# A change to a kernel

A Trainium2 kernel in Tile for eight cores. Each change is traced through the code before it is run; then its result is given, and at the end why.

## The reference

~~~python
import numpy as np
import jax
import jax.numpy as jnp
def _softmax(x, axis=-1):
    return jax.nn.softmax(x, axis=axis)
def _gelu(x):
    return jax.nn.gelu(x, approximate=True)
def _silu(x):
    return jax.nn.silu(x)
def _sigmoid(x):
    return jax.nn.sigmoid(x)
def _layernorm(x, axis=-1, eps=1e-5):
    m = jnp.mean(x, axis=axis, keepdims=True)
    v = jnp.var(x, axis=axis, keepdims=True)
    return (x - m) / jnp.sqrt(v + eps)
def _scatter_add(tgt, idx, src, axis=0):
    return tgt.at[idx].add(src)
def _segment_sum(src, seg, n):
    return jax.ops.segment_sum(src, seg, n)
kernel_name = 'mk_conv_preact_d1_conv_nchw64_8447ec'
def setup_float32(seed: int = 0):
    np.random.seed(seed)
    _w = jnp.asarray
    def _rec_inputs():
        import jax
        import jax.numpy as jnp
        _gk = jax.random.key(0)
        x = -0.0009438 + 1 * jax.random.normal(jax.random.fold_in(_gk, 1), (2, 64, 96, 96), jnp.float32)
        return x
    x = _rec_inputs()
    def _L0_conv_setup():
        import jax, jax.numpy as jnp
        import numpy as np
        C = 64
        def conv1x1(x, w, b):
            return jnp.einsum('bchw,oc->bohw', x, w) + b[None, :, None, None]
        key = jax.random.key(0)
        ks = jax.random.split(key, 7)
        B, H, W = (2, 96, 96)
        s = 1.0 / np.sqrt(C)
        return {'frame': jax.random.normal(ks[0], (B, C, H, W), dtype=jnp.float32), 'theta_w': jax.random.uniform(ks[1], (C, C), jnp.float32, -s, s), 'theta_b': jax.random.uniform(ks[2], (C,), jnp.float32, -s, s), 'phi_w': jax.random.uniform(ks[3], (C, C), jnp.float32, -s, s), 'phi_b': jax.random.uniform(ks[4], (C,), jnp.float32, -s, s), 'W_w': jax.random.uniform(ks[5], (C, C), jnp.float32, -s, s), 'W_b': jax.random.uniform(ks[6], (C,), jnp.float32, -s, s)}
    _L0_conv_all = _L0_conv_setup()
    _L0_conv_in = {k: v for k, v in _L0_conv_all.items() if k in ('theta_w', 'theta_b', 'phi_w', 'phi_b', 'W_w', 'W_b', )}
    del _L0_conv_all
    return {
        "x": x,
        "L0_conv_theta_w": _L0_conv_in["theta_w"],
        "L0_conv_theta_b": _L0_conv_in["theta_b"],
        "L0_conv_phi_w": _L0_conv_in["phi_w"],
        "L0_conv_phi_b": _L0_conv_in["phi_b"],
        "L0_conv_W_w": _L0_conv_in["W_w"],
        "L0_conv_W_b": _L0_conv_in["W_b"],
    }
def reference_float32(x, L0_conv_theta_w, L0_conv_theta_b, L0_conv_phi_w, L0_conv_phi_b, L0_conv_W_w, L0_conv_W_b):
    import jax
    import jax.numpy as jnp
    def _L0_conv_ref(frame, theta_w, theta_b, phi_w, phi_b, W_w, W_b):
        import jax, jax.numpy as jnp
        import numpy as np
        C = 64
        def conv1x1(x, w, b):
            return jnp.einsum('bchw,oc->bohw', x, w) + b[None, :, None, None]
        B, Cc, H, Wd = frame.shape
        N = H * Wd
        x = conv1x1(frame, theta_w, theta_b).reshape(B, Cc, N).transpose(0, 2, 1)
        y = conv1x1(frame, phi_w, phi_b).reshape(B, Cc, N)
        scores = jnp.einsum('bnc,bcm->bnm', x, y)
        attn = jax.nn.softmax(scores, axis=1)
        z = jnp.einsum('bnm,bnc->bmc', attn.transpose(0, 2, 1).transpose(0, 2, 1), x)
        z = jnp.einsum('bnm,bmc->bnc', attn, x)
        z = z.transpose(0, 2, 1).reshape(B, Cc, H, Wd)
        return conv1x1(z, W_w, W_b)
    def _gn(v, G=32, eps=1e-5):
        B_, C_, H_, W_ = v.shape
        g = v.reshape(B_, G, C_ // G, H_, W_)
        m = jnp.mean(g, axis=(2, 3, 4), keepdims=True)
        s = jnp.var(g, axis=(2, 3, 4), keepdims=True)
        return ((g - m) / jnp.sqrt(s + eps)).reshape(v.shape)
    def _ln_c(v, eps=1e-6):
        m = jnp.mean(v, axis=1, keepdims=True)
        s = jnp.var(v, axis=1, keepdims=True)
        return (v - m) / jnp.sqrt(s + eps)
    def _ln_t(v, eps=1e-5):
        m = jnp.mean(v, axis=-1, keepdims=True)
        s = jnp.var(v, axis=-1, keepdims=True)
        return (v - m) / jnp.sqrt(s + eps)
    def _to_tokens(v):
        B_, C_, H_, W_ = v.shape
        return v.reshape(B_, C_, H_ * W_).transpose(0, 2, 1)
    def _from_tokens(t, like):
        B_, C_, H_, W_ = like.shape
        return t.transpose(0, 2, 1).reshape(B_, C_, H_, W_)
    x = x + _L0_conv_ref(_gn(x), L0_conv_theta_w, L0_conv_theta_b, L0_conv_phi_w, L0_conv_phi_b, L0_conv_W_w, L0_conv_W_b)
    return x
_drawn_inputs = setup_float32
def setup_float32(seed=0):
    import zlib
    import numpy as np
    out = dict(_drawn_inputs(seed))
    spreads = {}
    factors = {}
    for name, (base, spread) in spreads.items():
        noise = np.random.default_rng([zlib.crc32(name.encode()), seed]).standard_normal(out[name].shape)
        drawn = base * np.exp(spread * noise) if base else spread * noise
        out[name] = jnp.asarray(drawn.astype(out[name].dtype))
    for name, factor in factors.items():
        out[name] = (out[name] * factor).astype(out[name].dtype)
    return out
def setup_inputs():
    return {k: jnp.asarray(v).astype(jnp.bfloat16) for k, v in setup_float32(0).items()}
def reference(**inputs):
    out = reference_float32(**{k: v.astype(jnp.float32) for k, v in inputs.items()})
    return jax.tree.map(lambda v: v.astype(jnp.bfloat16), out)
~~~

## The kernel

This version passes the check below.

~~~python
from concourse import bass, mybir
FP32 = mybir.dt.float32
BF16 = mybir.dt.bfloat16
I32 = mybir.dt.int32
ACT = mybir.ActivationFunctionType
ALU = mybir.AluOpType
AX = mybir.AxisListType
PE = mybir.EngineType.PE
ACTE = mybir.EngineType.Activation
DVE = mybir.EngineType.DVE
POOL = mybir.EngineType.Pool
NB = 2
C = 64
N = 9216
HN = N // 2
NQ = N // 8
HQ = NQ // 2
ST = 8
NST = N // (128 * ST)
EPS = 1e-5
VLAG = 5
FLAG = 6
ALAG = 10
NE = 8
PIECES = [[(0, 0, 512, 0, 0, 0), (0, 512, 512, 1, 0, 1), (0, 1024, 128, 2, 0, 0), (1, 0, 128, 2, 128, 0)],
          [(1, 128, 512, 0, 0, 1), (1, 640, 512, 1, 0, 0)]]
SPAN = [(0, 1280), (1280, 2304)]
PIECES3 = [[(0, 0, 512, 0, 0, 0), (0, 512, 512, 1, 0, 1), (0, 1024, 128, 2, 0, 0)],
           [(1, 0, 512, 0, 0, 1), (1, 512, 512, 1, 0, 0)],
           [(1, 1024, 128, 0, 0, 0)]]
SPAN3 = [(0, 1152), (1152, 2176), (2176, 2304)]
def input_shard_spec():
    return {}
def kernel(tc, ins, outs):
    nc = tc.nc
    x = ins["x"]
    tw, tb = ins["L0_conv_theta_w"], ins["L0_conv_theta_b"]
    pw, pb = ins["L0_conv_phi_w"], ins["L0_conv_phi_b"]
    ww, wb = ins["L0_conv_W_w"], ins["L0_conv_W_b"]
    out = outs[0]
    xf = x.rearrange("b c h w -> b c (h w)")
    of = out.rearrange("b c h w -> b c (h w)")
    groups8 = [list(range(8))]
    with tc.sbuf_pool(name="const", bufs=1) as cp, \
         tc.sbuf_pool(name="small", bufs=3) as sp, \
         tc.sbuf_pool(name="ebuf", bufs=1) as ep, \
         tc.psum_pool(name="ps", bufs=1) as pp:
        def ctile(shape, dt, name):
            return cp.tile(shape, dt, name=name)
        xq = [ctile([128, HQ], BF16, f"xq{b}") for b in range(NB)]
        xd = [ctile([128, NQ], BF16, f"xd{b}") for b in range(NB)]
        xr = [ctile([128, HN], BF16, f"xr{b}") for b in range(NB)]
        wts = ctile([C, 3, C], BF16, "wts")
        bia = ctile([C, 2], BF16, "bia")
        wbb = ctile([128, 1], BF16, "wbb")
        pid = nc.sync.partition_id()
        no = nc.sync.snap(pid * NQ)
        no2 = nc.sync.snap(pid * NQ + HQ)
        def load_q(b):
            nc.sync.dma_start(out=xq[b][0:C, :], in_=xf[b, :, bass.ds(no, HQ)])
            nc.sync.dma_start(out=xq[b][C:128, :], in_=xf[b, :, bass.ds(no2, HQ)])
        def load_d(b):
            for h in range(2):
                nc.sync.dma_start(out=xd[b][h * C:(h + 1) * C, :], in_=xf[b, :, bass.ds(no, NQ)])
        def load_r(b, lo, hi):
            for h in range(2):
                nc.scalar.dma_start(out=xr[b][h * C:(h + 1) * C, lo:hi], in_=xf[b, :, h * HN + lo: h * HN + hi])
        load_q(0)
        load_r(0, 0, 512)
        load_d(0)
        nc.gpsimd.dma_start(out=wts[:, 0, :], in_=tw[:, :])
        nc.gpsimd.dma_start(out=wts[:, 1, :], in_=pw[:, :])
        nc.gpsimd.dma_start(out=bia[:, 1:2], in_=pb[:].rearrange("(c o) -> c o", o=1))
        nc.gpsimd.dma_start(out=wts[:, 2, :], in_=ww[:, :])
        nc.gpsimd.dma_start(out=bia[:, 0:1], in_=tb[:].rearrange("(c o) -> c o", o=1))
        for h in range(2):
            nc.gpsimd.dma_start(out=wbb[h * C:(h + 1) * C, :], in_=wb[:].rearrange("(c o) -> c o", o=1))
        ri = ctile([128, 128], I32, "ri")
        ci = ctile([128, 128], I32, "ci")
        rj = ctile([128, 128], I32, "rj")
        cj = ctile([128, 128], I32, "cj")
        eq = ctile([128, 128], FP32, "eq")
        gmat = ctile([128, 128], FP32, "gmat")
        cmat = ctile([128, 128], FP32, "cmat")
        bmask = ctile([128, 128], FP32, "bmask")
        idd = ctile([C, 2, C], BF16, "idd")
        half = ctile([128, 1], FP32, "half")
        tbb = ctile([128, 128], BF16, "tbb")
        wT8 = ctile([128, 8, C], BF16, "wT8")
        SB = [pp.tile([128, 3, 512], FP32, name="SA"), pp.tile([128, 2, 512], FP32, name="SB")]
        Z0 = pp.tile([128, 512], FP32, name="Z0")
        Z1t = pp.tile([128, HQ - 512], FP32, name="Z1")
        U = pp.tile([128, 512], FP32, name="U")
        V = U
        Z1 = Z1t[:]
        d_ = [dict() for _ in range(NB)]
        def stats_local(b):
            st = ctile([128, 2, 6], FP32, f"st{b}")
            for k in range(2):
                nc.vector.bn_stats(out=st[:, k, :], in_=xq[b][:, k * (HQ // 2):(k + 1) * (HQ // 2)])
            al = ctile([128, 8, 12], FP32, f"stall{b}")
            with tc.collective(replica_groups=groups8, shared_outs=[al[:]], sems=1) as cc:
                inc = cc.remote_dma_broadcast_einops(al[:], st[:].rearrange("p a b -> p (a b)"),
                                                     remote_sem=cc.sems[0], repeat="R p f -> S p R f")
                cc.wait_inc(cc.sems[0], inc, acquire=[al[:]])
            d_[b]["stall"] = al
        def stats_a(b):
            d = d_[b]
            mv = ctile([128, 2], FP32, f"mv{b}")
            nc.vector.bn_aggr(out=mv[:], in_=d["stall"][:].rearrange("p a b -> p (a b)"))
            nc.vector.scalar_tensor_tensor(out=mv[:, 1:2], in0=mv[:, 0:1], scalar=mv[:, 0:1],
                                           in1=mv[:, 1:2], op0=ALU.mult, op1=ALU.add)
            d["mv"] = mv
        def stats_b(b):
            nc.tensor.matmul(V[:, 0:2], lhsT=gmat[:], rhs=d_[b]["mv"][:], start=True, stop=True)
            nc.tensor.matmul(V[:, 2:3], lhsT=cmat[:], rhs=d_[b]["mv"][:, 0:1], start=True, stop=True)
        def stats_c(b):
            gs = ctile([128, 3], FP32, f"gs{b}")
            nc.vector.tensor_copy(out=gs[:], in_=V[:, 0:3])
            var = ctile([128, 1], FP32, f"var{b}")
            nc.vector.tensor_mul(var[:], gs[:, 0:1], gs[:, 0:1])
            nc.vector.tensor_sub(var[:], gs[:, 1:2], var[:])
            nc.vector.tensor_scalar(out=var[:], in0=var[:], scalar1=0.0, scalar2=EPS, op0=ALU.max, op1=ALU.add)
            rstd = ctile([128, 1], FP32, f"rstd{b}")
            nc.gpsimd.tensor_tensor(out=rstd[:], in0=var[:], in1=half[:], op=ALU.pow)
            d_[b].update(gs=gs, rstd=rstd, xc=ctile([128, NQ], BF16, f"xc{b}"))
        def center_m(b, lo, hi, eng):
            sl = xr[b][:, lo:hi]
            eng.tensor_scalar(out=sl, in0=sl, scalar1=d_[b]["gs"][:, 0:1], scalar2=None, op0=ALU.subtract)
        def center_n(b, lo, hi, eng):
            eng.tensor_scalar(out=d_[b]["xc"][:, lo:hi], in0=xd[b][:, lo:hi], scalar1=d_[b]["gs"][:, 2:3],
                              scalar2=None, op0=ALU.subtract)
        def scale_u(b):
            al = ctile([128, 2, 128], BF16, f"al{b}")
            nc.vector.tensor_scalar(out=al[:], in0=mt0[:], scalar1=d_[b]["rstd"][:], scalar2=None, op0=ALU.mult)
            d_[b].update(al=al, u=ctile([128, 2, HN], BF16, f"u{b}"))
        def scale_v(b):
            pr = ctile([128, 128], BF16, f"pr{b}")
            nc.vector.tensor_scalar(out=pr[:], in0=pt0[:], scalar1=d_[b]["rstd"][:], scalar2=None, op0=ALU.mult)
            d_[b]["pr"] = pr
        def u_both(b, lo, hi):
            d = d_[b]
            w = hi - lo
            for k in range(2):
                nc.tensor.matmul(U[:, k * w:(k + 1) * w], lhsT=d["al"][:, k, :], rhs=xr[b][:, lo:hi],
                                 start=True, stop=True)
            nc.vector.tensor_scalar(out=d["u"][:, :, lo:hi], in0=U[:, 0:2 * w].rearrange("p (k w) -> p k w", k=2),
                                    scalar1=cst[:], scalar2=d["rstd"][:], op0=ALU.add, op1=ALU.mult)
        def u_stage(b, s):
            d = d_[b]
            sl = slice(s * 512, (s + 1) * 512)
            nc.tensor.matmul(U[:], lhsT=d["al"][:, 0, :], rhs=xr[b][:, sl], start=True, stop=True)
            nc.vector.tensor_scalar(out=d["u"][:, 0, sl], in0=U[:], scalar1=cst[:], scalar2=d["rstd"][:],
                                    op0=ALU.add, op1=ALU.mult)
            for h in range(2):
                nc.sync.dma_start(out=d["u"][(1 - h) * C:(2 - h) * C, 1, sl], in_=d["u"][h * C:(h + 1) * C, 0, sl])
        def v_stage(b, s):
            nc.tensor.matmul(V[:], lhsT=tbb[:], rhs=wT8[:].rearrange("p a b -> p (a b)"), start=True, stop=False)
            for j in range(4):
                lo = s * 512 + j * 128
                nc.tensor.matmul(V[:, j * 128:(j + 1) * 128], lhsT=xr[b][:, lo:lo + 128], rhs=d_[b]["pr"][:],
                                 start=False, stop=(j == 3))
        free = list(range(NE))
        ebuf = {}
        extra = ctile([128, 4], FP32, "extra")
        sums = {}
        land = {}
        vts = {}
        def scores(b, s, t, acc):
            d = d_[b]
            pair = t // 2
            if t % 4 == 0:
                jb = free.pop(0)
                ebuf[b, s, t // 4] = (jb, ep.tile([128, 4, NQ], BF16, name=f"e{jb}"))
            if t == 0:
                sums[b, s] = sp.tile([128, ST], FP32, name="sums")
            e = ebuf[b, s, t // 4][1]
            ef = e[:].rearrange("p a b -> p (a b)")
            off = (pair % 2) * 2 * NQ
            col = (s * 4 + pair) * 128
            steps = [t % 2] if not acc else ([0] if t % 2 == 0 else [1, 2])
            for k in steps:
                sb = SB[k % 2]
                lo, hi = (SPAN3 if acc else SPAN)[k]
                for h, c0, w, bank, bc, r in (PIECES3 if acc else PIECES)[k]:
                    nc.tensor.matmul(sb[:, bank, bc:bc + w],
                                     lhsT=d["u"][r * C:(r + 1) * C, int(r != h), col:col + 128],
                                     rhs=d["xc"][r * C:(r + 1) * C, c0:c0 + w], start=True, stop=True)
                kw = {}
                if acc:
                    dst = sums[b, s][:, t:t + 1] if k < 2 else extra[:, pair:pair + 1]
                    kw = dict(accum_out=dst)
                nc.scalar.activation(out=ef[:, off + lo:off + hi],
                                     in_=sb[:].rearrange("p a b -> p (a b)")[:, 0:hi - lo], func=ACT.Exp, **kw)
            if acc and t % 2 == 1:
                nc.vector.tensor_add(sums[b, s][:, t:t + 1], sums[b, s][:, t:t + 1], extra[:, pair:pair + 1])
        def tree(b, s, q, levels, prev=None):
            prev = ebuf[b, s, q][1][:] if prev is None else prev
            for lv in levels:
                w = NQ >> (lv + 1)
                nxt = sp.tile([128, 4, w], BF16, name=f"tree{lv}", bufs=1)
                nc.vector.tensor_tensor(out=nxt[:], in0=prev[:, :, 0:w], in1=prev[:, :, w:2 * w], op=ALU.add)
                prev = nxt[:]
            if levels[-1] == 3:
                nc.vector.reduce_sum(out=sums[b, s][:, q * 4:q * 4 + 4], in_=prev, axis=AX.X)
            return prev
        def gather_sums(b, s):
            L = ctile([128, 8, ST], FP32, f"land{b}_{s}")
            with tc.collective(replica_groups=groups8, shared_outs=[L[:]], sems=1) as cc:
                inc = cc.remote_dma_broadcast_einops(L[:], sums[b, s][:], remote_sem=cc.sems[0],
                                                     repeat="R p f -> S p R f")
                cc.wait_inc(cc.sems[0], inc, acquire=[L[:]])
            land[b, s] = L
        def normalise(b, s):
            tot = sp.tile([128, ST], FP32, name="tot")
            nc.vector.reduce_sum(out=tot[:], in_=land[b, s][:].rearrange("p r t -> p t r"), axis=AX.X)
            rec = sp.tile([128, ST], FP32, name="rec")
            nc.vector.reciprocal(out=rec[:], in_=tot[:])
            vt = sp.tile([128, ST, C], BF16, name="vt")
            nc.vector.tensor_tensor(out=vt[:], in0=V[:].rearrange("p (t c) -> p t c", t=ST),
                                    in1=rec[:].unsqueeze(2).to_broadcast([128, ST, C]), op=ALU.mult)
            vts[b, s] = vt
        def av(b, s, t):
            first, last = (s == 0 and t == 0), (s == NST - 1 and t == ST - 1)
            jb, e = ebuf[b, s, t // 4]
            for zt, lo, hi in ((Z0[:], 0, 512), (Z1, 512, HQ)):
                for h in range(2):
                    nc.tensor.matmul(zt[h * C:(h + 1) * C, :], lhsT=vts[b, s][:, t, :],
                                     rhs=e[:, t % 4, h * HQ + lo:h * HQ + hi], start=first, stop=last)
            if t % 4 == 3:
                free.append(jb)
        mine = [ctile([128, HQ], BF16, f"mine{b}") for b in range(NB)]
        every = [ctile([128, 8, HQ], BF16, f"every{b}") for b in range(NB)]
        def evac(b):
            for zt, lo, hi in ((Z0[:], 0, 512), (Z1, 512, HQ)):
                nc.vector.scalar_tensor_tensor(out=mine[b][:, lo:hi], in0=zt, scalar=wbd[:], in1=xq[b][:, lo:hi],
                                               op0=ALU.add, op1=ALU.add)
        def deliver(b):
            with tc.collective(replica_groups=groups8, shared_outs=[every[b][:]], sems=1) as cc:
                inc = cc.remote_dma_broadcast_einops(every[b][:], mine[b][:], remote_sem=cc.sems[0],
                                                     repeat="R P F -> S P R F")
                cc.wait_inc(cc.sems[0], inc, acquire=[every[b][:]])
            for h in range(2):
                nc.sync.dma_start(
                    out=of[b].rearrange("c (r f) -> c r f", r=8)[:, :, h * HQ:(h + 1) * HQ],
                    in_=every[b][h * C:(h + 1) * C, :, :])
        with tc.manual_schedule(engines={PE, ACTE, DVE, POOL}):
            nc.gpsimd.iota(ri[:], [[0, 128]], base=0, channel_multiplier=1)
            nc.gpsimd.iota(ci[:], [[1, 128]], base=0, channel_multiplier=0)
            nc.scalar.preload_act_table(ACT.Exp)
            stats_local(0)
            nc.vector.memset(half[:], -0.5)
            nc.vector.tensor_scalar(out=rj[:], in0=ri[:], scalar1=63, scalar2=None, op0=ALU.bitwise_and)
            nc.vector.tensor_scalar(out=cj[:], in0=ci[:], scalar1=63, scalar2=None, op0=ALU.bitwise_and)
            nc.vector.tensor_tensor(out=eq[:], in0=rj[:], in1=cj[:], op=ALU.is_equal)
            nc.vector.tensor_scalar(out=cmat[:], in0=eq[:], scalar1=0.5, scalar2=None, op0=ALU.mult)
            nc.vector.tensor_scalar(out=rj[:], in0=rj[:], scalar1=1, scalar2=None, op0=ALU.logical_shift_right)
            nc.vector.tensor_scalar(out=cj[:], in0=cj[:], scalar1=1, scalar2=None, op0=ALU.logical_shift_right)
            nc.vector.tensor_tensor(out=eq[:], in0=rj[:], in1=cj[:], op=ALU.is_equal)
            nc.vector.tensor_scalar(out=gmat[:], in0=eq[:], scalar1=0.25, scalar2=None, op0=ALU.mult)
            nc.vector.tensor_tensor(out=idd[:, 0, :], in0=ri[0:C, 0:C], in1=ci[0:C, 0:C], op=ALU.is_equal)
            nc.vector.tensor_copy(out=idd[:, 1, :], in_=idd[:, 0, :])
            nc.vector.tensor_scalar(out=rj[:], in0=ri[:], scalar1=64, scalar2=None, op0=ALU.bitwise_and)
            nc.vector.tensor_scalar(out=cj[:], in0=ci[:], scalar1=64, scalar2=None, op0=ALU.bitwise_and)
            nc.vector.tensor_tensor(out=bmask[:], in0=rj[:], in1=cj[:], op=ALU.is_equal)
            nc.vector.memset(tbb[:], 0.0)
            nc.vector.memset(wT8[:], 0.0)
            mt0 = ctile([128, 2, 128], FP32, "mt0")
            pt0 = ctile([128, 128], FP32, "pt0")
            wtd = ctile([C, 2, 2, C], BF16, "wtd")
            cst = ctile([128, 1], FP32, "cst")
            wbd = ctile([128, 1], FP32, "wbd")
            nc.vector.tensor_copy(out=wtd[:, 0], in_=wts[:, 0, :].unsqueeze(1).to_broadcast([C, 2, C]))
            nc.vector.tensor_copy(out=wtd[:, 1], in_=wts[:, 1, :].unsqueeze(1).to_broadcast([C, 2, C]))
            thd = wtd[:, 0].rearrange("p a b -> p (a b)")
            phd = wtd[:, 1].rearrange("p a b -> p (a b)")
            nc.tensor.matmul(U[:, 0:128], lhsT=phd, rhs=thd, start=True, stop=True)
            nc.vector.tensor_tensor(out=mt0[:, 0, :], in0=U[:, 0:128], in1=bmask[:], op=ALU.mult)
            nc.vector.tensor_tensor(out=mt0[:, 1, :], in0=U[:, 0:128], in1=mt0[:, 0, :], op=ALU.subtract)
            nc.tensor.matmul(V[:, 0:1], lhsT=thd, rhs=bia[:, 1:2], start=True, stop=True)
            nc.vector.tensor_copy(out=cst[:], in_=V[:, 0:1])
            stats_a(0)
            stats_b(0)
            stats_c(0)
            center_m(0, 0, 512, nc.vector)
            center_n(0, 0, NQ, nc.vector)
            scale_u(0)
            u_both(0, 0, 128)
            load_r(0, 512, 2560)
            load_r(0, 2560, HN)
            load_q(1)
            load_d(1)
            def setup(slot):
                if slot == 0:
                    u_both(0, 128, 320)
                    u_both(0, 320, 512)
                    center_m(0, 512, 2560, nc.vector)
                    center_m(0, 2560, HN, nc.vector)
                elif slot == 1:
                    u_stage(0, 1)
                elif slot == 2:
                    nc.tensor.matmul(U[0:C, 0:128], lhsT=wts[:, 2, :], rhs=idd[:].rearrange("p a b -> p (a b)"),
                                     start=True, stop=True)
                    nc.vector.tensor_copy(
                        out=wT8[0:C].rearrange("p (a b) c -> p a (b c)", a=4),
                        in_=U[0:C, 0:128].unsqueeze(1).to_broadcast([C, 4, 128]))
                    nc.vector.tensor_copy(out=tbb[0:C, :], in_=bia[:, 0:1].to_broadcast([C, 128]))
                elif slot == 3:
                    nc.tensor.matmul(U[:, 0:128], lhsT=thd, rhs=wT8[0:C, 0:2, :].rearrange("p a b -> p (a b)"),
                                     start=True, stop=True)
                    nc.vector.tensor_tensor(out=pt0[:], in0=U[:, 0:128], in1=bmask[:], op=ALU.mult)
                    scale_v(0)
                    nc.vector.tensor_copy(out=wbd[:], in_=wbb[:])
                elif slot == 14:
                    stats_local(1)
                    load_r(1, 0, HN)
                elif slot == 20:
                    stats_a(1)
                elif slot == 23:
                    stats_b(1)
                elif slot == 24:
                    stats_c(1)
                elif slot == 30:
                    center_n(1, 0, HQ, nc.gpsimd)
                    center_n(1, HQ, NQ, nc.gpsimd)
                    scale_u(1)
                elif slot == 39:
                    scale_v(1)
                elif slot in (28, 29, 36, 37, 38, 44, 45, 46, 47):
                    k = (28, 29, 36, 37, 38, 44, 45, 46, 47).index(slot)
                    center_m(1, k * 512, (k + 1) * 512, nc.gpsimd)
            todo = []
            slot = 0
            def at(when, fn):
                todo.append((when, fn))
            def run():
                todo.sort(key=lambda e: e[0])
                due = [f for w, f in todo if w <= slot]
                todo[:] = [(w, f) for w, f in todo if w > slot]
                for f in due:
                    f()
            for b in range(NB):
                for s in range(NST):
                    lastst = b == NB - 1 and s == NST - 1
                    for t in range(ST):
                        acc = lastst and t >= 4
                        scores(b, s, t, acc)
                        setup(slot)
                        run()
                        if t == 1 and not (b == 0 and s == 0):
                            nb, ns = (b, s + 1) if s + 1 < NST else (b + 1, 0)
                            if nb < NB:
                                u_stage(nb, ns)
                        slot += 1
                        if t % 4 == 3 and not acc:
                            head = tree(b, s, t // 4, [0])
                            at(slot, lambda b=b, s=s, q=t // 4, p=head: tree(b, s, q, [1, 2, 3], p))
                    base = slot
                    at(base, lambda b=b, s=s: gather_sums(b, s))
                    at(base + VLAG, lambda b=b, s=s: v_stage(b, s))
                    at(base + FLAG, lambda b=b, s=s: normalise(b, s))
                    for t in range(ST):
                        at(base + ALAG + (t // 2) * 2, lambda b=b, s=s, t=t: av(b, s, t))
                    if s == NST - 1:
                        at(base + ALAG + ST - 2, lambda b=b: evac(b))
                        at(base + ALAG + ST - 1, lambda b=b: deliver(b))
            while todo:
                run()
                slot += 1
~~~

## The check

Each version is built for the chip and then run in the instruction-level simulator with its race detector on. The run must end, and the outputs must be finite and agree with the reference within bounds. A version can fail by a data race, a semaphore race, a deadlock, NaN or inf, wrong values, a read of memory that it has not written, or a refusal by the build. The simulator fills memory that was never written with NaN and refuses most reads of bytes that still belong to an earlier tile. Tile gives a tile its slot at its first write; tiles of one tag take their slots in the order in which the code first writes them, while other ready work may be reordered; a deadlock over slots is found when the kernel is built.

## Change 1, to the kernel above

~~~diff
--- before.py
+++ after.py
@@ -316,9 +316,9 @@
                     load_r(1, 0, HN)
                 elif slot == 20:
                     stats_a(1)
-                elif slot == 23:
+                elif slot == 25:
                     stats_b(1)
-                elif slot == 24:
+                elif slot == 26:
                     stats_c(1)
                 elif slot == 30:
                     center_n(1, 0, HQ, nc.gpsimd)
~~~

### Trace

1. The diff has one hunk with two lines.
   - `stats_b(1)` moves from slot 23 to slot 25. It runs two matmuls into `V[:, 0:2]` and `V[:, 2:3]`.
   - `stats_c(1)` moves from slot 24 to slot 26. It copies `V[:, 0:3]` into `gs1`, then makes `var1` and `rstd1`.
   - No shape, tag, pool or semaphore changes. The PSUM tile is `U`, because `V = U`.

2. Slot arithmetic: N = 9216 and ST = 8 give NST = 9216/1024 = 9. Batch 0 takes slots 0 to 71 and batch 1 takes 72 to 143. Within a slot the order is `scores`, `setup(slot)`, `run()`, then the `t == 1` block with `u_stage`. The `elif` chain has no other branch for 25 or 26, so both calls still run once.

3. Are the producers of `stats_b(1)` ready? `stats_a(1)` at slot 20 writes `mv1`, five slots before slot 25. `gmat` and `cmat` date from the prologue. This closes on those lines.

4. Are the consumers still later than slot 26? `center_m(1, 0, 512)` is at 28, `center_n` and `scale_u(1)` at 30, and `scale_v(1)` at 39. All read `gs1` or `rstd1` after 26, so no name is missing.

5. Who else writes the `U` bank? `v_stage` runs at base + 5, with base = 8(s+1): slots 13, 21, 29. `normalise` reads it at 14, 22, 30. Neither pair spans 25 or 26. The `tree`, `gather_sums` and `av` entries do not touch `U`.

6. `u_stage` runs under `if t == 1 and not (b == 0 and s == 0)`, so at slots 9, 17, 25, 33 and on. In the old placement, slots 23 and 24 have t = 7 and t = 0, with no `u_stage` between them. In the new placement slot 25 has s = 3, t = 1, so `u_stage(0, 4)` follows `stats_b(1)` in the same slot.

7. Does that call overwrite the statistics? It issues `nc.tensor.matmul(U[:], lhsT=d["al"][:, 0, :], rhs=xr[b][:, sl], start=True, stop=True)`, which covers all 512 columns on 128 partitions. With `start=True` the data is overwritten; the Trainium skill's PSUM page says a first matmul clears the written bits and overwrites. Columns 0 to 2 then hold products of batch 0 pixels 2048 to 2050.

8. Could this be a race instead? PE is scheduled manually in program order, and the Trainium skill's TensorE page says matmuls complete in program order. Tile tracks the accesses to the one tile `U`, so `stats_c`'s copy is ordered after `u_stage`'s matmul and after its vector read. The stale read is deterministic: `gs1[:, 0:3]` takes u products on every schedule.

9. Size of those values: weights are uniform within ±1/8, variance 1/192. An entry of `mt0` sums 64 products, standard deviation about 8/192 = 0.042. A `U` element sums 64 of these times normalised x, about 0.33. So gs[:,0] and gs[:,1] are roughly zero-mean of size 0.33.

10. `var = gs1 - gs0*gs0`, then `op0=ALU.max` with 0 and `op1=ALU.add` EPS. Over half the channels should have a negative difference and get var = 1e-5, so `rstd` is about 316. No NaN arises in the pow itself, since the base is positive.

11. Follow batch 1. `scale_u(1)` multiplies `mt0` rows by about 316. A raw `U` element becomes about 0.042 × 316 × sqrt(40) = 84, then `scalar2=d["rstd"]` multiplies by 316 again on those rows: about 26000. The score sums some 40 such channels times centred x of size 1: about 1.6e5, of either sign.

12. `nc.scalar.activation(..., func=ACT.Exp)` subtracts no maximum. fp32 exp overflows near 88, so from slot 72 a large share of the elements of `e` exceed the range and become inf. Row sums become inf, `rec` becomes 0, `vt` becomes 0, and `av` multiplies 0 by inf, which is NaN in `Z0` and `Z1`, then in `mine1` and the output.

13. Weighing: no hang, race or refusal arises from the move, and batch 0 is untouched. The certain fault is the overwritten statistics in slot 25. It gives wrong statistics for batch 1, and the overflow in the unshifted exponential is expected to turn them into inf and NaN rather than finite wrong values.

Verdict before the run: it produces NaN or inf (chance of passing: 2 in 100).

### Result

The version produced NaN or inf.

~~~text
concourse.bass_interp.WorkerFailure: Worker process crashed during simulation: 1 (exit code 1), 2 (exit code 1), 3 (exit code 1), 4 (exit code 1), 5 (exit code 1), 6 (exit code 1), 7 (exit code 1), 8 (exit code 1)
Worker 1 raised bass_rust.NonfiniteError: dt.float32@SA_142_set:[[1536, 128], [1, 1280]]_acted has 85225 nonfinite elements, 52.0172119140625%
(The other workers' errors are in this exception's `raised`, and on stderr.)
~~~

## Trying a fix

Step 7 found it: `u_stage(0, 4)` overwrites `V[:, 0:3]` in slot 25. The message's 1280 columns on 128 partitions are `SPAN[0]`, the exponentials of `SA`; 85225 of 163840 elements is its 52.017 percent, the overflow step 12 expects.

~~~diff
--- before.py
+++ after.py
@@ -317,7 +317,7 @@
                 elif slot == 20:
                     stats_a(1)
-                elif slot == 25:
+                elif slot == 26:
                     stats_b(1)
-                elif slot == 26:
+                elif slot == 27:
                     stats_c(1)
                 elif slot == 30:
~~~

At slots 26 and 27 the pair follows the `u_stage` of slot 25 and precedes `v_stage` at 29 and `u_stage` at 33, so nothing writes `U` between the matmuls and the copy. `gs1` and `rstd1` exist before `center_m` at 28, the first reader. No tile, semaphore or byte is added. The statistics remain later than in the original kernel, and every other value is as there, so little risk remains. Chance of passing: 96 in 100.

The patched version passed the check.

By the code, slots 26 and 27 keep every write to `U` out of the gap between the two statistics matmuls and the copy, and the pass bears this out; the patched version was not run on a chip. The patch cures the fault. It puts each part one slot later than the change asked, so `stats_c(1)` is one slot before `center_m` at 28, not two. By the code, both calls in slot 26 would also do.

## Why change 1 failed

The deciding rule is in the code and on the Trainium skill's PSUM page: a matmul with `start=True` overwrites what it covers; keeping the program's order between accesses to one tile does not bring back an earlier value. Before the change the pair at slots 23 and 24 lay between the `v_stage` and `normalise` of 21 and 22 and the `u_stage` of 25. On a chip the harm is the same (not run): the same overwrite in the same matmul order corrupts batch 1's statistics.

The trace in hindsight. The forecast was right. Step 7 decided it, resting on step 6's slot count, and the patched version bears both out. Step 7 is false in one detail: columns 0 to 2 holding "products of batch 0 pixels 2048 to 2050" is true of partitions 0 to 63 only. `xr` holds the second half on partitions 64 to 127, and `mt0[:, 0, :]` is masked by block, so those partitions hold pixels 6656 to 6658 (4608 + 2048 on). Step 8 is right about the order but wrong to call the read "stale": the copy takes the newest value of `U`, and the statistics are the older one that it misses. The sizes in steps 9 to 11 recount. The message does not tell inf from NaN. Step 12's later chain (`rec` 0, then 0 times inf) was not reached, since the simulator stopped at the `Exp` result.

To carry over. When a two-part producer and consumer pair is moved to other slots, list every other writer of the shared PSUM tile, including aliases such as `V = U`, that the program order now places between the two.
